# A change to a kernel

A Trainium2 kernel in raw Bass. Each change is traced through the code before it is run; then its result is given, and at the end why.

## The inputs

From the reference program:

~~~python
kernel_name = 'mk_decoder_preln_d2_seqx_r4_87e854'
~~~

The reference program's inputs, by name, type and shape:

~~~text
x: float32 [16, 256, 256]
ctx_1024: float32 [16, 256, 256]
fside_BxSxS2_0: float32 [16, 256, 256]
mask_BxS2_if1: int32 [16, 256]
L0_attn_q: float32 [256]
L0_attn_k: float32 [256]
L0_attn_log_decay: float32 [16]
L0_attn_norm_weight: float32 [256]
L0_attn_o_w: float32 [256, 256]
L0_xattn_Wq: float32 [256, 256]
L0_xattn_bq: float32 [256]
L0_xattn_Wk: float32 [256, 256]
L0_xattn_bk: float32 [256]
L0_xattn_Wv: float32 [256, 256]
L0_xattn_bv: float32 [256]
L0_xattn_Wo: float32 [256, 256]
L0_xattn_bo: float32 [256]
L0_ffn_gate_w: float32 [8, 256]
L0_ffn_w1: float32 [8, 256, 1024]
L0_ffn_b1: float32 [8, 1024]
L0_ffn_w2: float32 [8, 1024, 256]
L0_ffn_b2: float32 [8, 256]
L1_attn_ln1_g: float32 [256]
L1_attn_ln1_b: float32 [256]
L1_attn_ln2_g: float32 [256]
L1_attn_ln2_b: float32 [256]
L1_attn_time_decay: float32 [256]
L1_attn_time_first: float32 [256]
L1_attn_time_mix_k: float32 [256]
L1_attn_time_mix_v: float32 [256]
L1_attn_time_mix_r: float32 [256]
L1_attn_att_Wk: float32 [256, 256]
L1_attn_att_Wv: float32 [256, 256]
L1_attn_att_Wr: float32 [256, 256]
L1_attn_att_Wo: float32 [256, 256]
L1_attn_cm_k: float32 [256]
L1_attn_cm_r: float32 [256]
L1_attn_ffn_Wk: float32 [1024, 256]
L1_attn_ffn_Wr: float32 [256, 256]
L1_attn_ffn_Wv: float32 [256, 1024]
L1_xattn_Wq: float32 [256, 256]
L1_xattn_bq: float32 [256]
L1_xattn_Wk: float32 [256, 256]
L1_xattn_bk: float32 [256]
L1_xattn_Wv: float32 [256, 256]
L1_xattn_bv: float32 [256]
L1_xattn_Wo: float32 [256, 256]
L1_xattn_bo: float32 [256]
L1_xattn_lambda_bias: float32 []
L1_ffn_weight: float32 [256, 256]
L1_ffn_bias: float32 [256]
~~~

## The kernel

This version passes the check below. Parts that the changes do not touch are left out, as marked.

~~~python
from contextlib import ExitStack
import concourse.bass as bass
from concourse import mybir
F32 = mybir.dt.float32
BF16 = mybir.dt.bfloat16
F16 = mybir.dt.float16
FP8 = mybir.dt.float8e4
I32 = mybir.dt.int32
U32 = mybir.dt.uint32
ALU = mybir.AluOpType
ACT = mybir.ActivationFunctionType
AX = mybir.AxisListType
P = 128
B = 16
S = 256
# ... lines 16 to 19 left out
TB = S // P
DC = D // P
E = 8
HID = 1024
HC = HID // P
LN_EPS = 1e-5
HEAD = 1
class Chain:
    def __init__(self, eng, sem):
        self.eng, self.sem, self.n = eng, sem, 0
    def done(self, ins):
        self.n += 1
        return ins.then_inc(self.sem, 1)
# ... lines 33 to 47 left out
def transpose_blocks(pe, blocks, banks, ident, turned, freed):
    for g in range(0, len(blocks), 4):
# ... lines 50 to 52 left out
        for j, block in enumerate(blocks[g:g + 4]):
            last = pe.transpose(banks[n % len(banks)][:, j * P:(j + 1) * P], block, ident)
# ... lines 55 to 78 left out
def turns(eng, drain=False, ahead=1):
    after = 1 if ahead == 1 else 3
    yield 0, 0, 0
    with eng.Fori(0, (B - 1 - after) // 2) as i:
        yield 2 * i + 1, i, 1
        yield 2 * i + 2, i + 1, 0
    for b in range(B - after, B + drain):
        yield b, b // 2, b % 2
def first(b):
    return isinstance(b, int) and b == 0
def has_next(b, ahead=1):
    return not isinstance(b, int) or b + ahead < B
def tile_of(X, b, t):
    return X[:, bass.ds(b * TB + t, 1), :].rearrange("p a d -> p (a d)")
OWN = ("chain_", "stood_", "loaded", "ctx_in", "raw_in", "zeroed", "scattered")
class Phase:
    def __init__(self, nc, name):
        self.nc, self.name, self.ctx, self.sems = nc, name, ExitStack(), []
        self.no_head = []
    def __enter__(self):
        self.ctx.__enter__()
# ... lines 100 to 103 left out
    def sb(self, name, shape, dt=F32):
        return self.ctx.enter_context(self.nc.sbuf_tensor(f"{self.name}_{name}", shape, dt))
    def ps(self, name, shape=(P, 512), dt=F32):
        return self.ctx.enter_context(self.nc.psum_tensor(f"{self.name}_{name}", list(shape), dt))
    def sem(self, name):
        self.sems.append(self.nc.alloc_semaphore(f"{self.name}_{name}"))
        return self.sems[-1]
    def own(self, name):
        sem = self.sem(name)
        self.no_head.append(sem)
        return sem
    def block(self):
        self.nc.all_engine_barrier()
        for sem in self.sems:
            if sem not in self.no_head:
                self.nc.sync.sem_inc(sem, HEAD)
        self.nc.all_engine_barrier()
        return self.ctx.enter_context(self.nc.Block())
def flat(ap):
    return ap.rearrange("p a b -> p (a b)")
def columns(vec):
    return vec.rearrange("(c p) -> p c", p=P)
def load_x(nc, x, X):
    x_v = x.rearrange("b (t p) d -> p (b t) d", p=P)
    with Phase(nc, "load") as ph:
        arrived = ph.own("arrived")
        block = ph.block()
        @block.sync
        def _(sp):
            for q in range(4):
                sp.dma_start(X[:, 8 * q:8 * q + 8, :], x_v[:, 8 * q:8 * q + 8, :]).then_inc(arrived, 16)
            sp.wait_ge(arrived, 64)
def store_x(nc, X, out):
    out_v = out.rearrange("b (t p) d -> p (b t) d", p=P)
    with Phase(nc, "store") as ph:
        stored = ph.own("stored")
        block = ph.block()
        @block.sync
        def _(sp):
            for q in range(4):
                sp.dma_start(out_v[:, 8 * q:8 * q + 8, :], X[:, 8 * q:8 * q + 8, :]).then_inc(stored, 16)
            sp.wait_ge(stored, 64)
def decay_attention(nc, ins, X):
    with Phase(nc, "dec") as ph:
        ident = ph.sb("ident", [P, P])
        groups = ph.sb("groups", [P, P])
        ones = ph.sb("ones", [P, 1])
        w_nat = ph.sb("w_nat", [P, DC, D])
        wt = ph.sb("wt", [P, DC, D])
# ... lines 153 to 167 left out
        rms = ph.sb("rms", [P, TB])
        minus_half = ph.sb("minus_half", [P, TB])
        p_t = [ph.ps(f"p_t{i}") for i in range(2)]
        p_y = [ph.ps(f"p_y{i}") for i in range(2)]
        p_m = [ph.ps(f"p_m{i}") for i in range(2)]
        loaded = ph.own("loaded")
        ident_ready, groups_ready = ph.sem("ident_ready"), ph.sem("groups_ready")
        turned, freed = ph.sem("turned"), ph.sem("freed")
        qk_ready, coef_sum, consts = ph.sem("qk_ready"), ph.sem("coef_sum"), ph.sem("consts")
        wt_ready = ph.sem("wt_ready")
        normed, turned_x, v_ready = ph.sem("normed"), ph.sem("turned_x"), ph.sem("v_ready")
        scanned, squared, y_ready, added = ph.sem("scanned"), ph.sem("squared"), ph.sem("y_ready"), ph.sem("added")
        measured, rstd_ready = ph.sem("measured"), ph.sem("rstd_ready")
        var_eps, mean_eps = ph.sem("var_eps"), ph.sem("mean_eps")
        sum_sq_ready, rms_ready = ph.sem("sum_sq_ready"), ph.sem("rms_ready")
        stood_p = ph.own("stood_p")
        chain_v, chain_a = ph.own("chain_v"), ph.own("chain_a")
        block = ph.block()
        @block.sync
        def _(sp):
            sp.dma_start(w_nat[:, :, :], ins["L0_attn_o_w"].rearrange("(c p) d -> p c d", p=P)).then_inc(loaded, 16)
            with nc.allow_non_contiguous_dma(reason="vectors of 256 numbers"):
                for dst, name in ((q_col, "L0_attn_q"), (k_col, "L0_attn_k"), (nw, "L0_attn_norm_weight")):
                    sp.dma_start(dst[:, :], columns(ins[name])).then_inc(loaded, 16)
                decay = ins["L0_attn_log_decay"].rearrange("(c h) -> h c", c=DC)
                for h in range(P // DH):
                    sp.dma_start(ld[h * DH:(h + 1) * DH, :],
                                 decay[h:h + 1, :].broadcast_to([DH, DC])).then_inc(loaded, 16)
        n_loads = 4 + P // DH
        @block.gpsimd
        def _(pool):
            make_identity(pool, ident[:, :], ident_ready)
            pool.memset(ones[:, :], 1.0).then_inc(groups_ready, 1)
            pool.memset(groups[:, :], 1.0).then_inc(groups_ready, 1)
            pool.memset(minus_half[:, :], -0.5).then_inc(groups_ready, 1)
            pool.wait_ge(groups_ready, 3 + HEAD)
            g3 = groups[:, :].rearrange("p (h r) -> p h r", r=DH)
            pool.affine_select(out=g3, in_=g3, compare_op=ALU.is_ge, fill=0.0, base=0,
                               pattern=[[-DH, P // DH], [0, DH]], channel_multiplier=1).then_inc(groups_ready, 1)
            pool.wait_ge(groups_ready, 4 + HEAD)
            pool.affine_select(out=g3, in_=g3, compare_op=ALU.is_ge, fill=0.0, base=DH - 1,
                               pattern=[[DH, P // DH], [0, DH]], channel_multiplier=-1).then_inc(groups_ready, 1)
            def norm_root(n):
                wait_alone(pool, stood_p, (measured, n + 1))
# ... lines 212 to 222 stand in the diff
            pe.wait_ge(ident_ready, 2 + HEAD)
            for ct in range(DC):
# ... lines 225 to 233 left out
            def turn_input(n, s):
                pe.wait_ge(normed, n + 1 + HEAD)
                if not first(n):
# ... lines 237 to 241 left out
                last.then_inc(turned_x, 1)
            def project(n, s):
                pe.wait_ge(scanned, n + 1 + HEAD)
                pe.wait_ge(squared, n + 1 + HEAD)
                if not first(n):
                    pe.wait_ge(added, n - 1 + HEAD)
# ... lines 248 to 254 left out
                                         wt[:, c, :], start=(c == 0), stop=(c == DC - 1))
                last.then_inc(y_ready, 1)
# ... lines 257 to 263 stand in the diff
                    project(b + 1, 1 - s)
        @block.scalar
        def _(act):
            act.wait_ge(loaded, 16 * n_loads)
            act.activation(lam[:, :], ld[:, :], ACT.Exp, scale=-1.0).then_inc(chain_a, 1)
            act.wait_ge(turned, 1 + HEAD)
            for c in range(DC):
                act.activation(wt[:, c, :], p_t[0][:, c * D:(c + 1) * D], ACT.Copy, scale=nw[:, c:c + 1]).then_inc(wt_ready, 1)
            act.wait_ge(consts, 1 + HEAD)
            def values(n, s):
                act.wait_ge(turned_x, n + 1 + HEAD)
                if not first(n):
                    act.wait_ge(scanned, n - 1 + HEAD)
                for c in range(DC):
                    last = act.activation(v[:, s, c, :], p_t[0][:, c * S:(c + 1) * S], ACT.Copy, scale=coef[:, c:c + 1])
                last.then_inc(v_ready, 1)
            def squares(n, s):
                act.wait_ge(scanned, n + 1 + HEAD)
                if not first(n):
                    act.wait_ge(y_ready, n - 1 + HEAD)
                act.activation(osq[:, s, :, :], o[:, s, :, :], ACT.Square).then_inc(squared, 1)
# ... lines 285 to 291 stand in the diff
                    values(b + 2, s)
        @block.vector
        def _(dve):
            dve.wait_ge(loaded, 16 * n_loads)
            dve.tensor_tensor(qk[:, :], q_col[:, :], k_col[:, :], ALU.mult).then_inc(qk_ready, 1)
            dve.wait_ge(chain_a, 1)
            chain = Chain(dve, chain_v)
# ... lines 299 to 304 left out
            def measure(n):
                layer_norm_stats(dve, chain, lambda t: tile_of(X, n, t), stats, aggr, measured)
            def norm(n, s):
                dve.wait_ge(rstd_ready, n + 1 + HEAD)
                layer_norm_apply(dve, lambda t: tile_of(X, n, t), lambda t: xn[:, s, t, :], aggr, rstd, normed)
            def scan(n, s):
                dve.wait_ge(v_ready, n + 1 + HEAD)
                for c in range(DC):
                    last = dve.tensor_tensor_scan(o[:, s, c, :], lam[:, c:c + 1].broadcast_to([P, S]),
                                                  v[:, s, c, :], 0.0, ALU.mult, ALU.add)
                last.then_inc(scanned, 1)
            measure(0)
# ... lines 317 to 332 stand in the diff
                                                    tile_of(X, b, t), ALU.mult, ALU.add)
                last.then_inc(added, 1)
                chain.close()
            dve.wait_ge(added, B + HEAD)
# ... lines 337 to 342 left out
def cross_attention(nc, ins, X, layer, causal):
# ... lines 344 to 346 left out
    with Phase(nc, f"xa{layer}") as ph:
# ... lines 348 to 394 left out
        names = ("loaded_w loaded_c ident_ready turned freed consts cast ones_set "
                 "measured var_eps rstd_ready normed turned_x x_ready c_ready k_proj k_read q_proj q_read v_proj v_read "
                 "q_ready k_ready v_ready off_ready neg_ready scored shifted exped p_turned p_copied_a p_copied_v pv sums_read sums_turned "
                 "o_ready turned_o oT_ready y_ready y_read added chain_v chain_a chain_p stood_v stood_p").split()
        (loaded_w, loaded_c, ident_ready, turned, freed, consts, cast, ones_set,
         measured, var_eps, rstd_ready, normed, turned_x, x_ready, c_ready, k_proj, k_read, q_proj, q_read, v_proj, v_read,
         q_ready, k_ready, v_ready, off_ready, neg_ready, scored, shifted, exped, p_turned, p_copied_a, p_copied_v, pv, sums_read, sums_turned,
         o_ready, turned_o, oT_ready, y_ready, y_read, added, chain_v, chain_a, chain_p, stood_v, stood_p) = (
            ph.own(n) if n.startswith(OWN) else ph.sem(n) for n in names)
        if not low:
            k_read, q_read, v_read = k_ready, q_ready, v_ready
        ctx_in = [ph.own(f"ctx_in{s}") for s in range(2)]
        raw_in = [ph.own(f"raw_in{s}") for s in range(2)]
        block = ph.block()
# ... lines 409 to 422 left out
        def has_next(b):
            return not isinstance(b, int) or b < B - 1
        @block.sync
        def _(sp):
            def load(b, h, s):
                sp.dma_start(ctx[:, s, :, :], ins["ctx_1024"][bass.ds(b, 1), :, :].rearrange("a (t p) d -> p (a t) d", p=P)).then_inc(ctx_in[s], 16)
                if causal:
                    sp.dma_start(raw[:, s, :], ins["mask_BxS2_if1"][bass.ds(b, 1), :].rearrange("a k -> (a k)").partition_broadcast(P)).then_inc(raw_in[s], 16)
                else:
                    sp.dma_start(raw[:, s, :, :], ins["fside_BxSxS2_0"][bass.ds(b, 1), :, :].rearrange("a (t p) k -> p (a t) k", p=P)).then_inc(raw_in[s], 16)
            load(0, 0, 0)
            for n, m in enumerate(("Wq", "Wk", "Wv", "Wo")):
                sp.dma_start(w_nat[:, n, :, :], ins[name + m].rearrange("(c p) d -> p c d", p=P)).then_inc(loaded_w, 16)
            with nc.allow_non_contiguous_dma(reason="vectors of 256 numbers"):
                for n, m in enumerate(("bq", "bk")):
                    sp.dma_start(cols[:, n, :], columns(ins[name + m])).then_inc(loaded_c, 16)
                for n, m in enumerate(("bv", "bo")):
                    sp.dma_start(rows[:, n, :], ins[name + m].partition_broadcast(P)).then_inc(loaded_c, 16)
                if not causal:
                    sp.dma_start(lam_b[:, :], ins["L1_xattn_lambda_bias"].partition_broadcast(P)).then_inc(loaded_c, 16)
            for b, h, s in turns(sp):
                if has_next(b):
                    if has_before(b):
                        sp.wait_ge(cast if low else turned_x, b + HEAD)
                        sp.wait_ge(neg_ready, b + HEAD)
                    load(b + 1, h + s, 1 - s)
        n_cols = 4 if causal else 5
        @block.gpsimd
        def _(pool):
# ... lines 452 to 469 left out
            def prepare(b, h, s):
                if low:
                    pool.wait_ge(ctx_in[s], 16 * h + 16)
                    wait_alone(pool, stood_p, (turned_x, b))
                    pool.tensor_copy(ctx_d[:, :, :], ctx[:, s, :, :]).then_inc(cast, 1)
                wait_alone(pool, stood_p, (measured, b + 1))
                inverse_root(pool, rstd[:, :], aggr[:, :, 1], 1.0, LN_EPS, minus_half[:, :], var_eps, rstd_ready, b, stood_p)
                pool.wait_ge(raw_in[s], 16 * h + 16)
                if not isinstance(b, int) or b >= 2:
                    pool.wait_ge(shifted, UNITS * (b - 1) + HEAD)
                pool.sem_inc(stood_p, 1)
                if causal:
                    pool.tensor_scalar(key_off[:, s, :], raw[:, s, :], 0.0, OFF, ALU.is_le, ALU.mult).then_inc(off_ready, 1)
                    wait_alone(pool, stood_p, (off_ready, b + 1))
# ... lines 484 to 492 left out
            for b, h, s in turns(pool):
# ... lines 494 to 497 left out
        @block.tensor
        def _(pe):
# ... lines 500 to 517 left out
            def turn_inputs(b, h, s):
# ... lines 519 to 521 left out
                else:
                    pe.wait_ge(ctx_in[s], 16 * h + 16)
# ... lines 524 to 527 left out
                turn(p_ad[1], lambda t: ctx_d[:, t, :] if low else ctx[:, s, t, :], turned_x)
# ... lines 529 to 535 left out
            def project_values(b):
                if not at(b, 0) and not at(b, 1):
                    pe.wait_ge(y_read, b - 1 + HEAD)
# ... lines 539 to 563 left out
            def sum_unit(b, s, m):
                t, j = divmod(m % UNITS, PAIRS)
                nk = keys(t) // P
                own, count = copied(m)
                pe.wait_ge(own, UNITS // 2 * b + count + HEAD)
# ... lines 569 to 596 left out
            for b, h, s in turns(pe, drain=True):
                for n in range(UNITS):
# ... lines 599 to 618 left out
                    if n == AT_Y and has_before(b):
                        pe.wait_ge(oT_ready, b + HEAD)
                        project_rows(p_a[0], oT, 3, y_ready)
# ... lines 622 to 628 left out
        @block.scalar
        def _(act):
            def read_x(b):
                act.wait_ge(turned_x, b + 1 + HEAD)
# ... lines 633 to 671 left out
            for b, h, s in turns(act, drain=True):
                for n in range(UNITS):
# ... lines 674 to 698 left out
                    if n == AT_O and has_before(b):
                        act.wait_ge(turned_o, b + HEAD)
                        if not at(b, 1):
                            act.wait_ge(y_ready, b - 1 + HEAD)
# ... lines 703 to 705 left out
                    if n == AT_Y and has_before(b) and low:
                        act.wait_ge(y_ready, b + HEAD)
                        if not at(b, 1):
                            act.wait_ge(added, b - 1 + HEAD)
                        act.activation(flat(y_r[:, :, :]), p_a[0][:, :], ACT.Copy).then_inc(y_read, 1)
# ... lines 711 to 714 left out
        @block.vector
        def _(dve):
            chain = Chain(dve, chain_v)
            def measure(b):
                layer_norm_stats(dve, chain, lambda t: tile_of(X, b, t), stats, aggr, measured)
            def norm(b):
                dve.wait_ge(rstd_ready, b + 1 + HEAD)
                if not at(b, 0):
                    dve.wait_ge(turned_x, b + HEAD)
                layer_norm_apply(dve, lambda t: tile_of(X, b, t), lambda t: xn[:, t, :], aggr, rstd, normed)
            def read_context(b):
                dve.wait_ge(turned_x, b + 1 + HEAD)
# ... lines 727 to 766 left out
            chain.done(dve.tensor_reduce(parity[:, :], side[:, :, :], AX.X, ALU.add))
# ... lines 768 to 780 left out
            measure(0)
            norm(0)
# ... lines 783 to 788 left out
            for b, h, s in turns(dve, drain=True):
                for n in range(UNITS):
# ... lines 791 to 833 left out
                    if n == AT_Y + 1 and has_before(b):
                        dve.wait_ge(y_read if low else y_ready, b + HEAD)
# ... lines 836 to 839 left out
                        if not low:
                            dve.sem_inc(y_read, 1)
# ... lines 842 to 845 left out
                        last.then_inc(added, 1)
# ... lines 847 to 851 left out
            dve.wait_ge(added, B + HEAD)
# ... lines 853 to 857 left out
def experts_ffn(nc, ins, X):
    rows_in = nc.dram_tensor("moe_rows_in", (NG * G, D), F32, kind="Internal").ap()
    rows_out = nc.dram_tensor("moe_rows_out", (NG * G, D), F32, kind="Internal").ap()
    with Phase(nc, "moe") as ph:
# ... lines 862 to 869 left out
        b1 = ph.sb("b1", [P, E * HC])
# ... lines 871 to 893 left out
        before = ph.sb("before", [P, NT, E])
# ... lines 895 to 919 left out
        s_ = {n: ph.own(n) if n.startswith(OWN) else ph.sem(n) for n in names}
# ... lines 921 to 923 left out
        block = ph.block()
# ... lines 925 to 937 left out
        def _(sp):
            sp.dma_start(gate[:, :], ins["L0_ffn_gate_w"]).then_inc(s_["loaded"], 16)
            sp.dma_start(b1_nat[:, :], ins["L0_ffn_b1"].rearrange("e (c p) -> (e c) p", p=P)).then_inc(s_["loaded"], 16)
            sp.dma_start(b2[:, :, :], ins["L0_ffn_b2"].partition_broadcast(P)).then_inc(s_["loaded"], 16)
            sp.wait_ge(s_["set_up"], 1 + HEAD)
            zero_src = zeros[:, :].unsqueeze(1).broadcast_to([P, NG * TG, D])
            sp.dma_start(rows_in.rearrange("(n p) d -> p n d", p=P), zero_src).then_inc(s_["zeroed"], 16)
            def load_weights(j, r):
                e = expert_of(sp, j)
                sp.dma_start(w1[:, r, :, :], ins["L0_ffn_w1"][bass.ds(e, 1), :, :].rearrange("a (c p) h -> p (a c) h", p=P)).then_inc(fed[r], 16)
                sp.dma_start(w2[:, r, :, :], ins["L0_ffn_w2"][bass.ds(e, 1), :, :].rearrange("a (c p) d -> p (a c) d", p=P)).then_inc(fed[r], 16)
            def load_rows(j, r):
                sp.dma_start(gx[:, r, :, :], rows_in[bass.ds(j * G, G), :].rearrange("(t p) d -> p t d", p=P)).then_inc(fed[r], 16)
            sp.wait_ge(s_["routed"], 1 + HEAD)
            for i, j, r in groups(sp):
                if isinstance(j, int) and j < RING:
                    load_weights(j, r)
                    if j == RING - 1:
                        sp.wait_ge(s_["scattered"], 16 * 2 * NT)
                        for k in range(RING):
                            load_rows(k, k)
                else:
                    sp.wait_ge(s_["y_ready"], j - RING + 1 + HEAD)
                    load_rows(j, r)
                    load_weights(j, r)
        @block.gpsimd
        def _(pool):
# ... lines 965 to 979 left out
            for b in range(2):
                wait_alone(pool, s_["stood_p"], (s_["measured"], b + 1))
                inverse_root(pool, rstd[:, :], aggr[:, :, 1], 1.0, LN_EPS, minus_half[:, :], s_["var_eps"], s_["rstd_ready"], b, s_["stood_p"])
            for b, h, s in turns(pool, ahead=2):
                if has_next(b, 2):
                    wait_alone(pool, s_["stood_p"], (s_["measured"], b + 3))
# ... lines 986 to 988 left out
            pool.wait_ge(s_["zeroed"], 16)
            for t in range(NT):
                for k in range(2):
                    pool.indirect_dma_start(rows_in, bass.IndirectOffsetOnAxis(ap=place_i[:, k, t:t + 1], axis=0),
                                            XN[:, t, :], None).then_inc(s_["scattered"], 16)
# ... lines 994 to 1002 left out
        def _(pe):
            pe.wait_ge(s_["loaded"], 48)
# ... lines 1005 to 1009 left out
            def turn_input(n, s):
# ... lines 1011 to 1016 left out
                last.then_inc(s_["turned_x"], 1)
# ... lines 1018 to 1049 left out
            for i, j, r in groups(pe):
# ... lines 1051 to 1067 left out
                last.then_inc(s_["y_ready"], 1)
        @block.scalar
        def _(act):
            act.wait_ge(s_["turned"], 1 + HEAD)
            act.activation(gateT[:, :, :].rearrange("p c e -> p (c e)"), p_t[:, 0:DC * E], ACT.Copy)
            act.activation(b1[:, :], p_t[:, 2 * P:2 * P + E * HC], ACT.Copy).then_inc(s_["freed"], 1)
            def read_input(n, s):
                act.wait_ge(s_["turned_x"], n + 1 + HEAD)
# ... lines 1076 to 1088 left out
            def store(j, r):
                act.wait_ge(s_["gy_ready"], j + 1 + HEAD)
                act.dma_start(rows_out[bass.ds(j * G, G), :].rearrange("(t p) d -> p t d", p=P), gy[:, r, :, :]).then_inc(kept[r], 16)
            for i, j, r in groups(act):
                e = expert_of(act, j)
                for n in range(HC // 2):
                    act.wait_ge(s_["hidden"], HC // 2 * j + n + 1 + HEAD)
                    if n == 0:
                        act.wait_ge(s_["y_ready"], j + HEAD)
# ... lines 1098 to 1105 left out
        def _(dve):
# ... lines 1107 to 1111 left out
            def measure(n):
                layer_norm_stats(dve, chain, lambda t: tile_of(X, n, t), stats, aggr, s_["measured"])
            def norm(n, s):
                dve.wait_ge(s_["rstd_ready"], n + 1 + HEAD)
                if not first(n):
                    dve.wait_ge(s_["turned_x"], n - 1 + HEAD)
                    dve.wait_ge(s_["noted"], n - 1 + HEAD)
                layer_norm_apply(dve, lambda t: tile_of(X, n, t), lambda t: XN_s[s][:, t, :], aggr, rstd, s_["normed"])
            measure(0)
            norm(0, 0)
            measure(1)
            norm(1, 1)
            chain.close()
            for b, h, s in turns(dve, ahead=2):
                if has_next(b, 2):
                    measure(b + 2)
                dve.wait_ge(s_["logits"], b + 1 + HEAD)
                dve.tensor_copy(lg[:, bass.ds(TB * b, TB), :], p_h[s][:, 0:TB * E].rearrange("p (t e) -> p t e", t=TB)).then_inc(s_["lg_read"], 1)
                if has_next(b, 2):
                    norm(b + 2, s)
# ... lines 1132 to 1137 left out
            for k, src in ((0, lg), (1, lg2)):
                step(dve.tensor_reduce(best[:, k, :], src[:, :, :], AX.X, ALU.max))
                step(dve.tensor_tensor(cand[:, :, :], src[:, :, :], by_tile(best[:, k, :]), ALU.is_equal))
                step(dve.tensor_tensor(cand[:, :, :], cand[:, :, :], by_expert(falling[:, :]), ALU.mult))
                step(dve.tensor_reduce(cmax[:, :], cand[:, :, :], AX.X, ALU.max))
# ... lines 1143 to 1151 left out
            step(dve.tensor_reduce(zsum[:, :], probs[:, :, :], AX.X, ALU.add))
# ... lines 1153 to 1166 left out
            step(dve.tensor_reduce(ngroups[:, :], over[:, :, :], AX.X, ALU.add))
# ... lines 1168 to 1173 left out
            for k in range(2):
                step(dve.tensor_tensor(cand[:, :, :], pick[:, k, :, :], before[:, :, :], ALU.mult))
                step(dve.tensor_reduce(place[:, k, :], cand[:, :, :], AX.X, ALU.add))
# ... lines 1177 to 1179 left out
            step(dve.tensor_reduce(owner[:, :], passed[:, :, :], AX.X, ALU.add))
# ... lines 1181 to 1187 left out
            for i, j, r in groups(dve):
# ... lines 1189 to 1191 left out
                dve.wait_ge(s_["y_ready"], j + 1 + HEAD)
# ... lines 1193 to 1196 left out
            for n in range(2 * NT):
# ... lines 1198 to 1201 left out
                dve.scalar_tensor_tensor(X[:, t, :], got[:, n % GR, :], wt[:, k, t:t + 1], X[:, t, :], ALU.mult, ALU.add).then_inc(s_["combined"], 1)
            dve.wait_ge(s_["combined"], 2 * NT + HEAD)
R_CAP = 85.0
def time_channel_mix(nc, ins, X):
    L = "L1_attn_"
    with Phase(nc, "mix") as ph:
# ... lines 1208 to 1258 left out
        names = ("loaded ident_ready set_up turned freed consts turned_x xa_ready mixed_ready projected vals_ready run_ready "
                 "d_fall d_gain top_ready d_old d_new fall_ready gain_ready old_ready new_ready r_capped er_ready scans_ready "
                 "part_a part_b part_c out_ready att_ready turned_m xc_ready mixed2_ready hidden relu_ready squared r2_ready "
                 "r2_capped kv_ready er2_ready g_ready g_sum added chain_v chain_p stood_v stood_p").split()
        sems = {n: ph.own(n) if n.startswith(OWN) else ph.sem(n) for n in names}
# ... lines 1264 to 1267 left out
        block = ph.block()
        s_ = sems
        n_blocks = (5 * 4 + 16 + 16) // 4
        @block.sync
        def _(sp):
            for n, m in enumerate(("att_Wk", "att_Wv", "att_Wr", "att_Wo", "ffn_Wr")):
                sp.dma_start(w_nat[:, n, :, :], ins[L + m].rearrange("(c p) d -> p c d", p=P)).then_inc(s_["loaded"], 16)
            sp.dma_start(fk_nat[:, :, :], ins[L + "ffn_Wk"].rearrange("(c p) d -> p c d", p=P)).then_inc(s_["loaded"], 16)
            sp.dma_start(fv_nat[:, :, :], ins[L + "ffn_Wv"].rearrange("(c p) d -> p c d", p=P)).then_inc(s_["loaded"], 16)
            with nc.allow_non_contiguous_dma(reason="vectors of 256 numbers"):
                for n, m in enumerate(vec_names):
                    sp.dma_start(vec[:, n, :], columns(ins[L + m])).then_inc(s_["loaded"], 16)
        n_loads = 7 + len(vec_names)
        @block.gpsimd
        def _(pool):
# ... lines 1283 to 1293 left out
            def root(k, b):
                wait_alone(pool, s_["stood_p"], (measured[k], b + 1))
                inverse_root(pool, rstd[:, k, :], aggr[:, k, :, 1], 1.0, LN_EPS, minus_half[:, :], var_eps[k], rstd_ready[k], b, s_["stood_p"])
# ... lines 1297 to 1310 left out
            def add(b):
# ... lines 1312 to 1314 left out
                pool.tensor_tensor(X[:, bass.ds(TB * b, TB), :], X[:, bass.ds(TB * b, TB), :], g[:, :, :], ALU.add).then_inc(s_["added"], 1)
# ... lines 1316 to 1321 left out
            for b, h, s in turns(pool, ahead=2):
# ... lines 1323 to 1329 left out
                if not first(b):
# ... lines 1331 to 1334 left out
        @block.tensor
        def _(pe):
            pe.wait_ge(s_["loaded"], 16 * n_loads)
# ... lines 1338 to 1358 left out
            turn(yn, p_t, s_["turned_x"])
            project(0)
            pe.wait_ge(normed[1], 2 + HEAD)
            turn(yn, p_t, s_["turned_x"])
            for b, h, s in turns(pe, ahead=2):
# ... lines 1364 to 1387 left out
                if has_next(b, 2):
                    pe.wait_ge(normed[1], b + 3 + HEAD)
                    turn(yn, p_t, s_["turned_x"])
# ... lines 1391 to 1397 left out
        @block.scalar
        def _(act):
            act.wait_ge(s_["loaded"], 16 * n_loads)
# ... lines 1401 to 1407 left out
            def read_input(n):
                act.wait_ge(s_["turned_x"], n + 1 + HEAD)
# ... lines 1410 to 1434 left out
            for b, h, s in turns(act, ahead=2):
# ... lines 1436 to 1456 left out
        @block.vector
        def _(dve):
            chain = Chain(dve, s_["chain_v"])
# ... lines 1460 to 1464 left out
            def measure(k, src):
                layer_norm_stats(dve, chain, src, stats[:, k, :, :], aggr[:, k, :, :], measured[k])
            def norm(k, b, src, dst):
                dve.wait_ge(rstd_ready[k], b + 1 + HEAD)
                layer_norm_apply(dve, src, dst, aggr[:, k, :, :], rstd[:, k, :], normed[k])
# ... lines 1470 to 1473 left out
            def measure_x(n):
                measure(0, lambda t: tile_of(X, n, t))
            def norm_x(n):
                norm(0, n, lambda t: tile_of(X, n, t), lambda t: tile_of(Y, n, t))
            def measure_y(n):
                wait_alone(dve, s_["stood_v"], (normed[0], n + 1))
                measure(1, lambda t: tile_of(Y, n, t))
            def norm_y(n):
                if not first(n):
                    dve.wait_ge(s_["turned_x"], n + HEAD)
                norm(1, n, lambda t: tile_of(Y, n, t), lambda t: yn[:, t, :])
# ... lines 1485 to 1549 left out
            for b, h, s in turns(dve, ahead=2):
# ... lines 1551 to 1554 left out
                measure(2, lambda t: tile_of(Y, b, t))
                if has_next(b, 2):
                    measure_x(b + 2)
                norm(2, b, lambda t: tile_of(Y, b, t), lambda t: zn[:, t, :])
# ... lines 1559 to 1576 left out
                dve.wait_ge(s_["added"], b + HEAD)
# ... lines 1578 to 1583 left out
                    mix_time(b + 2)
                chain.wait()
                dve.wait_ge(s_["kv_ready"], b + 1 + HEAD)
                dve.tensor_tensor(flat(g[:, :, :]), p_kv[:, :], flat(g[:, :, :]), ALU.mult).then_inc(s_["g_ready"], 1)
                chain.close()
            dve.wait_ge(s_["added"], B + HEAD)
def float8_ffn(nc, ins, X):
    FAR = 128.0
    with Phase(nc, "ffn") as ph:
        ident = ph.sb("ident", [P, P])
        ident_b = ph.sb("ident_b", [P, P], BF16)
        minus_half = ph.sb("minus_half", [P, TB])
        w_nat = ph.sb("w_nat", [P, DC, D])
# ... lines 1597 to 1610 left out
        xT = ph.sb("xT", [P, 2, DC, S], BF16)
        y16 = ph.sb("y16", [P, 2, TB, D], F16)
        y = ph.sb("y", [P, 2, TB, D])
        p_t = [ph.ps(f"p_t{i}", (P, 1024), BF16) for i in range(2)]
        p_y = [ph.ps(f"p_y{i}") for i in range(2)]
        names = ("loaded ident_ready ident_b_ready w_ready w_turned wt_ready measured var_eps rstd_ready normed quantised turned_x xT_ready "
                 "y_ready y_read biased added chain_v stood_p").split()
        s_ = {n: ph.own(n) if n.startswith(OWN) else ph.sem(n) for n in names}
        block = ph.block()
        @block.sync
        def _(sp):
            sp.dma_start(w_nat[:, :, :], ins["L1_ffn_weight"].rearrange("(c p) d -> p c d", p=P)).then_inc(s_["loaded"], 16)
            sp.dma_start(bias[:, :], ins["L1_ffn_bias"].partition_broadcast(P)).then_inc(s_["loaded"], 16)
        @block.gpsimd
        def _(pool):
            make_identity(pool, ident[:, :], s_["ident_ready"])
            pool.memset(minus_half[:, :], -0.5).then_inc(s_["ident_b_ready"], 1)
            pool.wait_ge(s_["ident_ready"], 2 + HEAD)
            pool.tensor_copy(ident_b[:, :], ident[:, :]).then_inc(s_["ident_b_ready"], 1)
            pool.wait_ge(s_["ident_b_ready"], 2 + HEAD)
            def norm_root(n):
                wait_alone(pool, s_["stood_p"], (s_["measured"], n + 1))
# ... lines 1633 to 1641 stand in the diff
        def _(pe):
            pe.wait_ge(s_["ident_b_ready"], 2 + HEAD)
            pe.wait_ge(s_["w_ready"], 1 + HEAD)
# ... lines 1645 to 1649 left out
            def turn_input(n, s):
# ... lines 1651 to 1654 left out
                last.then_inc(s_["turned_x"], 1)
            def multiply(n, s):
                pe.wait_ge(s_["xT_ready"], n + 1 + HEAD)
                if not first(n):
                    pe.wait_ge(s_["y_read"], n - 1 + HEAD)
                for t in range(TB):
                    for ic in range(DC):
                        last = pe.matmul(p_y[s][:, t * D:(t + 1) * D], xT[:, s, ic, t * P:(t + 1) * P], wt[:, ic, :],
                                         start=(ic == 0), stop=(ic == DC - 1))
                last.then_inc(s_["y_ready"], 1)
# ... lines 1665 to 1671 stand in the diff
                    turn_input(b + 2, s)
        @block.scalar
        def _(act):
            act.wait_ge(s_["w_turned"], 1 + HEAD)
            act.activation(flat(wt[:, :, :]), p_t[0][:, 0:512], ACT.Copy).then_inc(s_["wt_ready"], 1)
            def read_input(n, s):
                act.wait_ge(s_["turned_x"], n + 1 + HEAD)
                if not first(n):
                    act.wait_ge(s_["y_ready"], n - 1 + HEAD)
                act.activation(flat(xT[:, s, :, :]), p_t[s][:, 0:512], ACT.Copy).then_inc(s_["xT_ready"], 1)
            def read_product(n, s):
                act.wait_ge(s_["y_ready"], n + 1 + HEAD)
                if not first(n):
                    act.wait_ge(s_["biased"], n - 1 + HEAD)
                act.activation(flat(y16[:, s, :, :]), p_y[s][:, :], ACT.Copy).then_inc(s_["y_read"], 1)
# ... lines 1687 to 1693 stand in the diff
                    read_input(b + 2, s)
        @block.vector
        def _(dve):
            chain = Chain(dve, s_["chain_v"])
# ... lines 1698 to 1700 left out
            dve.wait_ge(s_["loaded"], 32)
# ... lines 1702 to 1715 left out
            def measure(n):
                layer_norm_stats(dve, chain, lambda t: tile_of(X, n, t), stats, aggr, s_["measured"])
            def norm(n):
                dve.wait_ge(s_["rstd_ready"], n + 1 + HEAD)
                for t in range(TB):
                    chain.done(dve.tensor_scalar(xn[:, t, :], tile_of(X, n, t), aggr[:, t, 0:1], rstd[:, t:t + 1], ALU.subtract, ALU.mult))
                chain.wait()
            def quantise(n, s):
                step(dve.tensor_copy(x8[:, :, :], xn[:, :, :], saturate=False))
                dve.tensor_copy(xq[:, s, :, :], x8[:, :, :]).then_inc(s_["quantised"], 1)
            for n in range(2):
# ... lines 1727 to 1744 stand in the diff
def build(nc, ins, out, phases):
    with ExitStack() as ctx:
        X = ctx.enter_context(nc.sbuf_tensor("X", [P, NT, D], F32))
        load_x(nc, ins["x"], X)
        for n in phases:
            PHASES[n](nc, ins, X)
        store_x(nc, X, out)
_INS = [
    "x", "ctx_1024", "fside_BxSxS2_0", "mask_BxS2_if1",
    "L0_attn_q", "L0_attn_k", "L0_attn_log_decay", "L0_attn_norm_weight", "L0_attn_o_w",
    "L0_xattn_Wq", "L0_xattn_bq", "L0_xattn_Wk", "L0_xattn_bk", "L0_xattn_Wv", "L0_xattn_bv", "L0_xattn_Wo", "L0_xattn_bo",
    "L0_ffn_gate_w", "L0_ffn_w1", "L0_ffn_b1", "L0_ffn_w2", "L0_ffn_b2",
# ... lines 1757 to 1763 left out
def kernel(**inputs):
# ... lines 1765 to 1768 left out
    arrays, ins = {}, {}
    for name in _INS:
        a = np.ascontiguousarray(inputs[name])
        a = a.reshape(a.shape or (1,))
        arrays[f"in_{name}_dram"] = a
        ins[name] = nc.dram_tensor(f"in_{name}_dram", a.shape, mybir.dt.from_np(a.dtype), kind="ExternalInput").ap()
    out = nc.dram_tensor("out_0_dram", (B, S, D), F32, kind="ExternalOutput").ap()
    build(nc, ins, out, range(len(PHASES)))
    r = run_bass_kernel_spmd(nc, [arrays], core_ids=[0])
    return r.results[0]["out_0_dram"]
~~~

## The check

Each version is built for the chip and then run in the instruction-level simulator with its race detector on. The run must end, and the outputs must be finite and agree with the reference within bounds. A version can fail by a data race, a semaphore race, a deadlock, NaN or inf, wrong values, a read of memory that it has not written, or a refusal by the build. The simulator fills memory that was never written with NaN and refuses most reads of bytes that still belong to an earlier tile. The race detector takes semaphore waits and drains, with what follows from them, as order. Queue order serves between TensorE's matmuls and transposes, except in the row-tile case below; on another engine it does not order a compute instruction's write after an earlier compute instruction's read, whatever the distance. It also counts as data races, when nothing orders them, two engines on one PSUM bank and 32-partition quadrant, reads included; two matmuls from different row tiles of one tiling mode into one bank and quadrant; and two Pool instructions in which different Q7 cores both read or both write the same 16 partitions, the cores being counted from each operand's start partition. A wait on an engine's compute instruction covers its earlier compute instructions. Most reads of SBUF or PSUM bytes last written under another tensor's name are refused, padding included.

## Change 1, to the kernel above

~~~diff
--- before.py
+++ after.py
@@ -212,11 +212,12 @@
                 inverse_root(pool, rstd[:, :], aggr[:, :, 1], 1.0, LN_EPS, minus_half[:, :], var_eps, rstd_ready, n, stood_p)
             norm_root(0)
             norm_root(1)
-            for b, h, s in turns(pool, ahead=2):
-                if has_next(b, 2):
-                    norm_root(b + 2)
+            norm_root(2)
+            for b, h, s in turns(pool, ahead=3):
                 wait_alone(pool, stood_p, (sum_sq_ready, b + 1))
                 inverse_root(pool, rms[:, :], sum_sq[:, :], 1.0 / D, 1e-6, minus_half[:, :], mean_eps, rms_ready, b, stood_p)
+                if has_next(b, 3):
+                    norm_root(b + 3)
         @block.tensor
         def _(pe):
             pe.wait_ge(loaded, 16 * n_loads)
@@ -257,7 +258,7 @@
             turn_input(0, 0)
             turn_input(1, 1)
             project(0, 0)
-            for b, h, s in turns(pe, ahead=2):
+            for b, h, s in turns(pe, ahead=3):
                 if has_next(b, 2):
                     turn_input(b + 2, s)
                 if has_next(b):
@@ -285,7 +286,7 @@
             values(0, 0)
             values(1, 1)
             squares(0, 0)
-            for b, h, s in turns(act, ahead=2):
+            for b, h, s in turns(act, ahead=3):
                 if has_next(b):
                     squares(b + 1, 1 - s)
                 if has_next(b, 2):
@@ -317,16 +318,18 @@
             norm(0, 0)
             measure(1)
             norm(1, 1)
+            measure(2)
             scan(0, 0)
             chain.close()
-            for b, h, s in turns(dve, ahead=2):
+            for b, h, s in turns(dve, ahead=3):
+                if has_next(b, 2):
+                    norm(b + 2, s)
                 if has_next(b):
                     scan(b + 1, 1 - s)
-                if has_next(b, 2):
-                    measure(b + 2)
-                    norm(b + 2, s)
                 dve.wait_ge(y_ready, b + 1 + HEAD)
                 dve.tensor_copy(sum_sq[:, :], p_m[s][:, 0:TB]).then_inc(sum_sq_ready, 1)
+                if has_next(b, 3):
+                    measure(b + 3)
                 dve.wait_ge(rms_ready, b + 1 + HEAD)
                 for t in range(TB):
                     last = dve.scalar_tensor_tensor(tile_of(X, b, t), p_y[s][:, t * D:(t + 1) * D], rms[:, t:t + 1],
@@ -1633,9 +1636,10 @@
                 inverse_root(pool, rstd[:, :], aggr[:, :, 1], 1.0, LN_EPS, minus_half[:, :], s_["var_eps"], s_["rstd_ready"], n, s_["stood_p"])
             norm_root(0)
             norm_root(1)
-            for b, h, s in turns(pool, ahead=2):
-                if has_next(b, 2):
-                    norm_root(b + 2)
+            norm_root(2)
+            for b, h, s in turns(pool, ahead=3):
+                if has_next(b, 3):
+                    norm_root(b + 3)
                 pool.wait_ge(s_["biased"], b + 1 + HEAD)
                 pool.tensor_tensor(X[:, bass.ds(TB * b, TB), :], y[:, s, :, :], X[:, bass.ds(TB * b, TB), :], ALU.add).then_inc(s_["added"], 1)
         @block.tensor
@@ -1665,7 +1669,7 @@
             turn_input(0, 0)
             turn_input(1, 1)
             multiply(0, 0)
-            for b, h, s in turns(pe, ahead=2):
+            for b, h, s in turns(pe, ahead=3):
                 if has_next(b):
                     multiply(b + 1, 1 - s)
                 if has_next(b, 2):
@@ -1687,7 +1691,7 @@
             read_input(0, 0)
             read_input(1, 1)
             read_product(0, 0)
-            for b, h, s in turns(act, ahead=2):
+            for b, h, s in turns(act, ahead=3):
                 if has_next(b):
                     read_product(b + 1, 1 - s)
                 if has_next(b, 2):
@@ -1727,18 +1731,19 @@
                 measure(n)
                 norm(n)
                 quantise(n, n)
+            measure(2)
             chain.close()
-            for b, h, s in turns(dve, ahead=2):
-                if has_next(b, 2):
-                    measure(b + 2)
+            for b, h, s in turns(dve, ahead=3):
+                if has_next(b, 2):
+                    norm(b + 2)
+                    quantise(b + 2, s)
+                if has_next(b, 3):
+                    measure(b + 3)
                 dve.wait_ge(s_["y_read"], b + 1 + HEAD)
                 if not first(b):
                     dve.wait_ge(s_["added"], b - 1 + HEAD)
                 last = dve.tensor_tensor(y[:, s, :, :], y16[:, s, :, :], bias[:, :].unsqueeze(1).broadcast_to([P, TB, D]), ALU.add)
                 last.then_inc(s_["biased"], 1)
-                if has_next(b, 2):
-                    norm(b + 2)
-                    quantise(b + 2, s)
                 chain.close()
             dve.wait_ge(s_["added"], B + HEAD)
 PHASES = [decay_attention, lambda nc, ins, X: cross_attention(nc, ins, X, 0, True), experts_ffn, time_channel_mix, lambda nc, ins, X: cross_attention(nc, ins, X, 1, False), float8_ffn]
~~~

### Trace

1. The hunks in order.
 - Decay Pool: `norm_root(2)` joins the prologue; in the loop the `rms` root comes first and `norm_root(b + 3)` last. Touches `aggr`, `rstd`, `sum_sq`, `rms`, `measured`, `rstd_ready`.
 - Decay PE and Act: only `ahead=3`.
 - Decay DVE: `measure(2)` before `scan(0, 0)`; a turn becomes norm(b+2), scan(b+1), `sum_sq` copy, measure(b+3), add. Touches `stats`, `aggr`, `xn[s]`, `o`, `X`.
 - Float8 Pool: `norm_root(2)` in the prologue, `norm_root(b + 3)` per turn.
 - Float8 PE and Act: only `ahead=3`.
 - Float8 DVE: `measure(2)` before the loop; norm(b+2), quantise(b+2, s) and measure(b+3) now precede the `y_read` wait. Touches `xn`, `x8`, `xq[s]`, `aggr`, `y[s]`.

2. Loop bounds. `after = 1 if ahead == 1 else 3` gives 3 for ahead 2 and 3 alike. All engines take turn 0, a Fori of (16-1-3)//2 = 6 trips covering b = 1..12, then 13, 14, 15. `has_next(b, 3)` is true for 0, always in the Fori (largest b+3 = 15, tiles 30 and 31 of 32), and false at 13. `has_next(13, 2)` still gives norm(15). Batches 0..15 are each measured, rooted and normed once: measures 0, 1, 2 in the prologue, 3 at turn 0, 4..15 in the loop. No count is off.

3. Decay, deadlock? Pool turn b: wait `sum_sq_ready` b+1, `rms`, then `norm_root(b + 3)` wanting `measured` b+4. DVE issues the `sum_sq` copy and measure(b+3) before `dve.wait_ge(rms_ready, b + 1 + HEAD)`, so Pool can finish both. DVE turn b+1 then waits `rstd_ready` for b+3, which Pool has issued. At turn 0, norm(2) needs Pool's prologue `norm_root(2)`, fed by `measure(2)`. `scan(0)` needs `values(0)`, which needs `turned_x` after norm(0). No cycle.

4. Decay, `aggr` and `rstd`, one copy each. Does measure(b+3) overwrite `aggr` under Pool's read for b+2? norm(b+2) begins with `dve.wait_ge(rstd_ready, n + 1 + HEAD)`, which follows that read. Does Pool's root for b+3 overwrite `rstd` under norm(b+2)? It waits for `measured` b+4, raised on DVE after norm(b+2), and such a wait covers earlier DVE instructions.
 DVE's own read of `aggr` in norm(b+2) before measure(b+3)'s write is a write after a read on one queue, needing a wait. The body of `layer_norm_stats` is left out; it receives `chain`, and the prologue already issues `norm(0, 0)` then `measure(1)` with nothing between, so any ordering of that pair must lie in the unseen body. No fault can be shown there.

5. Decay, `xn[s]`: norm(b+2, s) now comes ahead of scan(b+1). Its slot was read by `turn_input(b)`. Which DVE wait covers that read? scan(b) ran earlier, in turn b-1 or, for b = 0, in the prologue. It waited `v_ready` b+1, raised by `values(b)`, which waited `act.wait_ge(turned_x, n + 1 + HEAD)` for n = b. So `turn_input(b)` is complete. At turn 0, `scan(0, 0)` precedes the loop and gives this for slot 0. Closed.

6. Decay, the rest. scan(b+1) writes `o[1-s]`, last read by project(b-1) and squares(b-1); turn b-1 waited `y_ready` b, which follows project(b-1), which waited `squared` b. `sum_sq` is rewritten only after `rms_ready` b was waited in the former turn. `rms` is rewritten by Pool after `sum_sq_ready`, raised on DVE after the previous add. X tiles b, b+2 and b+3 are distinct, so the add does not touch what is measured. This phase shows no fault.

7. Float8, Pool and DVE progress. Pool turn b: `norm_root(b + 3)` wants `measured` b+4, which DVE raises before its `y_read` wait; Pool then waits `biased` b+1. DVE waits `added` b-1, from Pool's turn b-2. No cycle. `aggr` is safe: norm ends in `chain.wait()` after its reads, before measure(b+3). `rstd` follows as in step 4.

8. Float8, `xn` and `x8`. norm(b+2) writes `xn`, last read by the `step(...)` copy to `x8`. The body of `step` is left out; the later measure and the close also stand between. `x8` is rewritten in quantise(b+3) after norm's `chain.wait()`, whose chained instructions follow the previous copy into `xq`, so that read is covered.

9. Float8, `xq[s]`. quantise(b+2, s) ends with `dve.tensor_copy(xq[:, s, :, :], x8[:, :, :]).then_inc(s_["quantised"], 1)`. The slot held batch b for PE's `turn_input(b, s)`; its body is left out, but `quantised` hands over `xq` and `turned_x` reports the transposes. Formerly the write came after `dve.wait_ge(s_["y_read"], b + 1 + HEAD)`: `read_product(b)` waits `y_ready` b+1, multiply(b) waits `xT_ready` b+1, and `read_input(b)` waits `turned_x` b+1. So the old wait proved that PE had finished with the slot. Which wait proves it now?

10. Turn 0 by hand. DVE order: measure, norm and quantise of 0, the same of 1, `measure(2)`, close, norm(2), quantise(2, 0). The waits in it are `rstd_ready` for batches 0, 1, 2 and the chain. `rstd_ready` comes from Pool's `norm_root(0..2)`, whose only wait on another engine is for `measured`, a DVE semaphore. None descends from PE's `turn_input(0, 0)` or Act's `read_input(0, 0)`. The setup in the left-out lines 1702 to 1715 runs before quantise(0) and cannot vouch for a read of what quantise(0) writes. DVE's copy into `xq[:, 0]` and PE's read of batch 0 there are therefore unordered.

11. Does it heal later? Turn 1 writes slot 1. Turn 0 waited `y_read` 1, from `read_product(0)`, which Act issues after `read_input(1, 1)`; that covers `turn_input(1)`. Turn 2 writes slot 0 over batch 2. The latest `y_read` waited is 2, from `read_product(1)`, in Act turn 0 ahead of `read_input(2)`. PE likewise does `multiply(b + 1, 1 - s)` before `turn_input(b + 2, s)`, so multiply(1) precedes `turn_input(2)`. The Pool path reaches only `biased` 1 before `rstd_ready` for batch 4. The read is again uncovered. Middle turn 8 has `y_read` 8, from multiply(7), issued before `turn_input(8)`: uncovered. Turn 13, writing batch 15 over 13, is the same. The Trainium skill's overview says that engines run in parallel and synchronize only through semaphores, so program position orders nothing here.

12. Float8, `y[s]`: the write still follows the waits for `y_read` b+1 and `added` b-1, so Pool's read of batch b-2 is done. PE and Act keep their turn order.

13. Weighing. Decay shows no fault; its riskiest move, the earlier write to `xn[s]`, is closed by scan(b)'s `v_ready` wait. In the float8 phase, moving quantise above the `y_read` wait removes the only link from PE's read of `xq[s]` to its overwrite. The missing order at turn 0 exists on every schedule, so a detector working from waits should flag it even if the timing is benign. The forecast is a data race on `xq`.

Verdict before the run: it fails with a data race (chance of passing: 5 in 100).

### Result

The version failed with a data race.

~~~text
RaceCondition: Single-core race (core 0)
WRITE(ffn_xq) without proper synchronization with prior op READ(ffn_xq) which is PE instruction #8527, but this WRITE is only synchronized with PE instructions through #8522.
Prior Instruction I-11059 :  PE Matmult wait:S[ffn_quantised]>=2 out=[dt.bfloat16@ffn_p_t0_set:[[1024, 128], [1, 128]]] in=[dt.bfloat16@ffn_ident_b_set:[[128, 128], [1, 128]], dt.bfloat16@ffn_xq_set:[[1024, 128], [1, 128]]] start_tensor_calc=True stop_tensor_calc=True is_transpose=True tile_size=(128, 128) tile_position=(0, 0) 
Current Instruction I-11266 : DVE TensorCopy wait:S[ffn_chain_v]>=3 out=[dt.bfloat16@ffn_xq_set:[[1024, 128], [1, 512]]] in=[dt.float8e4@ffn_x8_set:[[512, 128], [1, 512]]]  update:S[ffn_quantised]++1
~~~

## Trying a fix

Steps 9 and 10 found this: `ffn_quantised` >= 2 marks PE #8527 as `turn_input(0, 0)`, reading slot 0; I-11266 is the final copy of `quantise(2, 0)`, ordered through PE #8522 only. A `turned_x` wait before `quantise(b + 2, s)` supplies the missing edge, also for the repeats in step 11.

~~~diff
--- before.py
+++ after.py
@@ -1737,4 +1737,5 @@
                 if has_next(b, 2):
                     norm(b + 2)
+                    dve.wait_ge(s_["turned_x"], b + 1 + HEAD)
                     quantise(b + 2, s)
                 if has_next(b, 3):
~~~

Count `b + 1 + HEAD` is reached by the last transpose of `turn_input(b, s)`, so every read of slot s precedes its overwrite. PE needs only `quantised` b+1 and products of earlier turns, so no cycle appears. All `turned_x` increments inside the block come from PE in order. The remaining risk is a later fault in the float8 loop that the first error hid, perhaps in the unseen chain helpers; that looks small. Chance of passing: 90 in 100.

The patched version passed the check.

The pass confirms that the `turned_x` wait cures the race in the simulator; the patched version was not run on a chip. The reorder stays. The wait also holds the `x8` copy; between the two copies in `quantise` it would suffice. The forecast's "PE needs only `quantised` b+1 and products" omits `xT_ready` and `y_read`, awaited in `multiply`; these lead back only to earlier DVE turns, so there is still no cycle. Assigning #8527 to `turn_input(0, 0)`, and taking `turned_x` to follow its last read of `xq`, rest on left-out lines.

## Why change 1 failed

Before the change, the `y_read` wait above `quantise` protected the slot: behind it stood `y_ready`, `xT_ready` and `turned_x`. The rule is the check's, that semaphore waits count as order, and the Trainium skill's overview calls unsynced concurrent access to the same memory a real hazard. A chip is therefore exposed too; whether the copy would overtake the read there was not tried.

The trace in hindsight. Steps 9 and 10 decided it, and they hold; step 11 rightly found that the gap returns. Those later turns were not reported, since the message names one pair.

Steps 4, 8 and 9 rested on the left-out bodies of `layer_norm_stats`, `step` and `turn_input`. The patched version keeps the reordered loops and the single `aggr`, `xn` and `x8`, and it passed, so the check found no fault in what steps 4 and 8 left to unseen lines. No second fault showed.

To carry over. When a write to a buffer that another engine reads is moved above a wait, trace whether that wait was what proved the other engine had finished reading it, and look for another semaphore path from that reader, starting at the first turn that reuses the buffer.
